# A change to a kernel

A Trainium2 kernel in raw Bass. Each change is traced through the code before it is run; then its result is given, and at the end why.

## The inputs

The reference program's inputs, by name, type and shape:

~~~text
r_X: float32 [16384, 39]
r_sparse_idx: int32 [16384, 26]
L0_rec_emb_tables: float32 [26, 10000, 64]
L0_rec_Wq: float32 [3, 64, 64]
L0_rec_Wk: float32 [3, 64, 64]
L0_rec_Wv: float32 [3, 64, 64]
L0_rec_Wres: float32 [3, 64, 64]
L0_rec_dnn_W1: float32 [1677, 256]
L0_rec_dnn_b1: float32 [256]
L0_rec_dnn_W2: float32 [256, 128]
L0_rec_dnn_b2: float32 [128]
L0_rec_out_W: float32 [1792, 1]
L0_rec_lin_W: float32 [39, 1]
L0_rec_lin_b: float32 [1]
~~~

## The kernel

This version passes the check below.

~~~python
import numpy as np
import concourse.bass as bass
from concourse import mybir
from contextlib import ExitStack
BATCH, FIELDS, DENSE, VOCAB, EMB = 16384, 26, 13, 10000, 64
HEADS, LAYERS, HIDDEN1, HIDDEN2 = 2, 3, 256, 128
FEATURES = FIELDS + DENSE
HD = EMB // HEADS
PE_ROWS = 128
FP = 32
PAIRS = 128
EXAMPLES = 2 * PAIRS
ITERATIONS = BATCH // EXAMPLES
CHUNK = 16
CHUNKS = PAIRS // CHUNK
QUADS = CHUNK // 4
BLOCKS = 4
COLS = CHUNK * FIELDS
QCOLS = 4 * FIELDS
UNITS = LAYERS * CHUNKS
PROJ, SCORE = 3, 2
FIRST = -PROJ - 2
TURN = CHUNKS - PROJ
VSLOTS = 4
TWINS = FIELDS // 2
PRODUCTS = 2 * (TWINS + 1)
DNN_SLOT, PER_SLOT = TURN, 4
H1_SLOT = DNN_SLOT + -(-PRODUCTS // PER_SLOT) - 1
L2_SLOT, X0_SLOT = H1_SLOT + 1, H1_SLOT + 2
FINAL_SLOT, SUM_SLOT, SIGMOID_SLOT = 2, 3, 4
def interacting_attention_recommender(nc, table, idx, offs, xt, wq, wk, wv, wr, w1, b1, w2, b2,
                                      ow_att, ow_dnn, lw, lb, out):
    fp32, fp32r, i32 = mybir.dt.float32, mybir.dt.float32r, mybir.dt.int32
    ALU = mybir.AluOpType
    ACT = mybir.ActivationFunctionType
    AX = mybir.AxisListType.X
    ctx = ExitStack()
    with ctx:
        def sb(name, shape, dt=fp32):
            return ctx.enter_context(nc.sbuf_tensor(name, shape, dt))
        def bank(name):
            return ctx.enter_context(nc.psum_tensor(name, [PE_ROWS, 512], fp32))
        def sem(name):
            return ctx.enter_context(nc.semaphore(name))
        w_att = sb("w_att", [PE_ROWS, LAYERS, 2, PE_ROWS])
        w_qk = sb("w_qk", [PE_ROWS, LAYERS, PE_ROWS])
        w_qk_parts = sb("w_qk_parts", [PE_ROWS, 2, LAYERS, PE_ROWS], fp32r)
        w1_emb = sb("w1_emb", [PE_ROWS, TWINS, HIDDEN1])
        w1_den = sb("w1_den", [DENSE, HIDDEN1])
        w2_sb = sb("w2_sb", [PE_ROWS, 2, HIDDEN2])
        b1_sb = sb("b1_sb", [PE_ROWS, 2])
        b2_sb = sb("b2_sb", [PE_ROWS, 1])
        ow_att_sb = sb("ow_att_sb", [PE_ROWS, FIELDS])
        ow_dnn_sb = sb("ow_dnn_sb", [PE_ROWS, 2, 2])
        lw_sb = sb("lw_sb", [FEATURES, 2, 2])
        lb_sb = sb("lb_sb", [2, 1])
        pick = sb("pick", [PE_ROWS, 2])
        ident = sb("ident", [PE_ROWS, PE_ROWS])
        idx_in = sb("idx_in", [QCOLS, PAIRS // 4 * 2], i32)
        offs_sb = sb("offs_sb", [QCOLS, 1], i32)
        idx_now = sb("idx_now", [QCOLS, PAIRS // 4 * 2], i32)
        rows = sb("rows", [QCOLS, PAIRS // 4, PE_ROWS])
        x0 = sb("x0", [PE_ROWS, CHUNKS, CHUNK, FP])
        x_dnn = sb("x_dnn", [PE_ROWS, TWINS, 2, CHUNKS, CHUNK])
        x = sb("x", [PE_ROWS, CHUNKS, CHUNK, FP])
        x_parts = sb("x_parts", [PE_ROWS, CHUNKS, 2, COLS], fp32r)
        high = [sb(f"high{i}", [PE_ROWS, COLS], fp32r) for i in range(2)]
        low = [sb(f"low{i}", [PE_ROWS, COLS], fp32r) for i in range(2)]
        high0 = [sb(f"high0_{i}", [PE_ROWS, COLS], fp32r) for i in range(2)]
        low0 = [sb(f"low0_{i}", [PE_ROWS, COLS], fp32r) for i in range(2)]
        q_sb = [sb(f"q_sb{i}", [PE_ROWS, CHUNK, FP]) for i in range(2)]
        k_bd = [sb(f"k_bd{i}", [PE_ROWS, CHUNK, BLOCKS, FIELDS]) for i in range(2)]
        v_sb = [sb(f"v_sb{i}", [PE_ROWS, QUADS, PE_ROWS]) for i in range(VSLOTS)]
        e_sb = [sb(f"e_sb{i}", [PE_ROWS, QUADS * BLOCKS, FIELDS]) for i in range(2)]
        pt_sb = sb("pt_sb", [PE_ROWS, QUADS * BLOCKS, FP])
        p_sb = sb("p_sb", [PE_ROWS, QUADS * BLOCKS, FP])
        pt_bd = [sb(f"pt_bd{i}", [PE_ROWS, QUADS * BLOCKS, 4, FP]) for i in range(2)]
        row_max = sb("row_max", [PE_ROWS, QUADS * BLOCKS])
        row_sum = sb("row_sum", [PE_ROWS, QUADS * BLOCKS])
        row_inv = sb("row_inv", [PE_ROWS, QUADS * BLOCKS])
        weighed = sb("weighed", [PE_ROWS, CHUNK, FIELDS])
        att_part = sb("att_part", [PE_ROWS, PAIRS])
        x_den = sb("x_den", [DENSE, 2, PAIRS])
        x_all = sb("x_all", [FEATURES, 2, PAIRS])
        h1 = sb("h1", [PE_ROWS, 2, 2, PAIRS])
        h2 = sb("h2", [PE_ROWS, 2, PAIRS])
        lin = sb("lin", [2, PAIRS])
        logit = sb("logit", [2, PAIRS])
        expneg = sb("expneg", [2, PAIRS])
        denom = sb("denom", [2, PAIRS])
        result = sb("result", [2, PAIRS])
        qk_ps = [bank("qk_ps0"), bank("qk_ps1")]
        v_ps, s_ps, o_ps, t_ps = (bank(n) for n in ("v_ps", "s_ps", "o_ps", "t_ps"))
        d_ps = [bank("d_ps0"), bank("d_ps1")]
        w_zeroed = sem("w_zeroed")
        buf_zeroed = sem("buf_zeroed")
        ident_ready = sem("ident_ready")
        att_w_loaded = sem("att_w_loaded")
        dnn_w_loaded = sem("dnn_w_loaded")
        offs_loaded = sem("offs_loaded")
        idx_loaded = sem("idx_loaded")
        w_parts_ready = sem("w_parts_ready")
        idx_ready = sem("idx_ready")
        gathered = [sem(f"gathered{c}") for c in range(CHUNKS)]
        x_den_loaded = sem("x_den_loaded")
        x_all_loaded = sem("x_all_loaded")
        xt_done = sem("xt_done")
        x0_ready = sem("x0_ready")
        low0_ready = sem("low0_ready")
        low_ready = sem("low_ready")
        parts_ready = [sem(f"parts_ready{c}") for c in range(CHUNKS)]
        qk_done, v_done = sem("qk_done"), sem("v_done")
        qk_ready, v_ready = sem("qk_ready"), sem("v_ready")
        s_done = sem("s_done")
        max_done, sub_done = sem("max_done"), sem("sub_done")
        exp_done = sem("exp_done")
        sum_done, inv_done, p_ready = sem("sum_done"), sem("inv_done"), sem("p_ready")
        pt_done = sem("pt_done")
        pt_ready = sem("pt_ready")
        o_done = sem("o_done")
        x_ready = sem("x_ready")
        weighed_done, att_done = sem("weighed_done"), sem("att_done")
        dnn_done = sem("dnn_done")
        h1_ready = sem("h1_ready")
        l2_done = sem("l2_done")
        h2_ready = sem("h2_ready")
        final_done = sem("final_done")
        lin_ready, logit_ready, expneg_ready = sem("lin_ready"), sem("logit_ready"), sem("expneg_ready")
        denom_ready, result_ready = sem("denom_ready"), sem("result_ready")
        stored = sem("stored")
        cleared, sp_cleared = sem("cleared"), sem("sp_cleared")
        def unit(it, s):
            n = it * UNITS + s
            return s % UNITS, n, not isinstance(n, int) or 0 <= n < ITERATIONS * UNITS
        def turn(it, s, back=0):
            i = it + (s // UNITS - back)
            return i, s >= 0 and (not isinstance(i, int) or 0 <= i < ITERATIONS)
        def wait(eng, semaphore, value):
            if not isinstance(value, int) or value > 0:
                eng.wait_ge(semaphore, value)
        def embedded(it, s, late):
            if 0 <= s - late - FIRST < CHUNKS and isinstance(it, int) and it == 0:
                yield 0, s - late - FIRST
            u = (s - late) % UNITS
            i, there = turn(it, s - late, back=-1)
            if there and X0_SLOT <= u < X0_SLOT + CHUNKS:
                yield i, u - X0_SLOT
        def inputs(it, s):
            return (it + s // UNITS) * ((LAYERS - 1) * CHUNKS) + (s % UNITS + 1)
        def over_slots(eng, slot):
            for s in range(FIRST, TURN):
                slot(0, s)
            with eng.Fori(0, ITERATIONS - 1) as it:
                for s in range(TURN, TURN + UNITS):
                    slot(it, s)
            for s in range(TURN, TURN + UNITS):
                slot(ITERATIONS - 1, s)
        DNN_LOADS = 16 * 14
        block = ctx.enter_context(nc.Block())
        @block.sync
        def _(sp):
            sp.dma_start(idx_in[:, :], idx[:, 0, :]).then_inc(idx_loaded, 16)
            sp.dma_start(offs_sb[:, :], offs).then_inc(offs_loaded, 16)
            halves = [slice(EMB * e, EMB * e + EMB) for e in range(2)]
            for half in halves:
                for kind, w in enumerate((wq, wk)):
                    sp.dma_start(w_qk[half, :, halves[kind]], w.rearrange("l f o -> f l o")).then_inc(att_w_loaded, 16)
            sp.wait_ge(w_zeroed, 3)
            for half in halves:
                for kind, w in enumerate((wv, wr)):
                    sp.dma_start(w_att[half, :, kind, half], w.rearrange("l f o -> f l o")).then_inc(att_w_loaded, 16)
            for e, half in enumerate(halves):
                sp.dma_start(w1_emb[half, :, :], w1[DENSE:, :].rearrange("(i t f) o -> t f i o", t=2, f=EMB)[e]).then_inc(dnn_w_loaded, 16)
                sp.dma_start(ow_att_sb[half, :], ow_att).then_inc(dnn_w_loaded, 16)
                sp.dma_start(ow_dnn_sb[:, e, e:e + 1], ow_dnn).then_inc(dnn_w_loaded, 16)
                sp.dma_start(lw_sb[:, e, e:e + 1], lw).then_inc(dnn_w_loaded, 16)
                sp.dma_start(lb_sb[e:e + 1, :], lb).then_inc(dnn_w_loaded, 16)
            sp.dma_start(w1_den[:, :], w1[0:DENSE, :]).then_inc(dnn_w_loaded, 16)
            sp.dma_start(x_den[:, :, :], xt[0, FIELDS:, :, :]).then_inc(x_den_loaded, 16)
            sp.dma_start(w2_sb[:, :, :], w2.rearrange("(k p) o -> p k o", p=PE_ROWS)).then_inc(dnn_w_loaded, 16)
            sp.dma_start(b1_sb[:, :], b1).then_inc(dnn_w_loaded, 16)
            sp.dma_start(b2_sb[:, :], b2).then_inc(dnn_w_loaded, 16)
            sp.dma_start(x_all[:, :, :], xt[0]).then_inc(x_all_loaded, 16)
            def move(c, of_high, of_low):
                for e, half in enumerate(halves):
                    sp.dma_start(x_parts[half, c, e, :].bitcast(fp32), of_high[half, :].bitcast(fp32)).then_inc(parts_ready[c], 16)
                    sp.dma_start(x_parts[halves[1 - e], c, e, :].bitcast(fp32), of_low[half, :].bitcast(fp32)).then_inc(parts_ready[c], 16)
            def slot(it, s):
                for i, c in embedded(it, s, 1):
                    wait(sp, low0_ready, i * CHUNKS + (c + 1))
                    sp.sem_inc(sp_cleared, 1)
                    move(c, high0[c % 2], low0[c % 2])
                u, n, there = unit(it, s - 1)
                if there and u < (LAYERS - 1) * CHUNKS:
                    wait(sp, low_ready, inputs(it, s - 1))
                    sp.sem_inc(sp_cleared, 1)
                    move(u % CHUNKS, high[u % 2], low[u % 2])
                i, there = turn(it, s, back=-1)
                if there and s % UNITS == H1_SLOT + 1:
                    wait(sp, dnn_done, i)
                    sp.sem_inc(sp_cleared, 1)
                    sp.dma_start(x_den[:, :, :], xt[i, FIELDS:, :, :]).then_inc(x_den_loaded, 16)
                if there and s % UNITS == TURN:
                    wait(sp, idx_ready, i)
                    sp.sem_inc(sp_cleared, 1)
                    sp.dma_start(idx_in[:, :], idx[:, i, :]).then_inc(idx_loaded, 16)
                i, there = turn(it, s, back=1)
                if there and s % UNITS == SIGMOID_SLOT:
                    wait(sp, result_ready, i + 1)
                    sp.sem_inc(sp_cleared, 1)
                    sp.dma_start(out[i], result[:, :]).then_inc(stored, 16)
                    if not isinstance(i, int) or i + 1 < ITERATIONS:
                        wait(sp, stored, (i + 1) * 16)
                        sp.sem_inc(sp_cleared, 1)
                        sp.dma_start(x_all[:, :, :], xt[i + 1]).then_inc(x_all_loaded, 16)
            over_slots(sp, slot)
            sp.wait_ge(stored, 16 * ITERATIONS)
        @block.gpsimd
        def _(pool):
            pool.memset(w_att[:, :, :, :], 0.0).then_inc(w_zeroed, 1)
            pool.memset(ow_dnn_sb[:, :, :], 0.0).then_inc(w_zeroed, 1)
            pool.memset(lw_sb[:, :, :], 0.0).then_inc(w_zeroed, 1)
            pool.memset(ident[:, :], 0.0).then_inc(ident_ready, 1)
            pool.wait_ge(ident_ready, 1)
            pool.affine_select(out=ident[:, :], in_=ident[:, :], compare_op=ALU.not_equal, fill=1.0,
                               base=0, pattern=[[-1, PE_ROWS]], channel_multiplier=1).then_inc(ident_ready, 1)
            pool.wait_ge(offs_loaded, 16)
            def gather(it, first):
                if not first:
                    for c in range(CHUNKS):
                        pool.wait_ge(gathered[c], it * (16 * 2 * QUADS))
                wait(pool, idx_loaded, (it + 1) * 16)
                pool.tensor_tensor(idx_now[:, :], idx_in[:, :], offs_sb[:, :].to_broadcast([QCOLS, PAIRS // 4 * 2]),
                                   ALU.add).then_inc(idx_ready, 1)
                pool.wait_ge(idx_ready, it + 1)
                pool.sem_inc(cleared, 1)
                for c in range(CHUNKS):
                    if not first:
                        pool.wait_ge(xt_done, it * CHUNKS + (c + 1 - CHUNKS))
                    pool.sem_inc(cleared, 1)
                    for g in range(c * QUADS, (c + 1) * QUADS):
                        for e in range(2):
                            pool.indirect_dma_start(
                                out=rows[:, g, EMB * e:EMB * e + EMB], out_offset=None, in_=table,
                                in_offset=bass.IndirectOffsetOnAxis(ap=idx_now[:, 2 * g + e:2 * g + e + 1], axis=0),
                            ).then_inc(gathered[c], 16)
            gather(0, True)
            with pool.Fori(1, ITERATIONS) as it:
                gather(it, False)
        @block.tensor
        def _(pe):
            def embed(it, c):
                wait(pe, gathered[c], (it + 1) * (16 * 2 * QUADS))
                wait(pe, x0_ready, it * CHUNKS + c)
                for g in range(QUADS):
                    last = pe.transpose(t_ps[:, g * QCOLS:(g + 1) * QCOLS], rows[:, c * QUADS + g, :], ident[0:QCOLS, 0:QCOLS])
                last.then_inc(xt_done, 1)
            pe.wait_ge(ident_ready, 2)
            pe.wait_ge(att_w_loaded, 16 * 8)
            pe.wait_ge(w_parts_ready, 2)
            def slot(it, s):
                u, n, there = unit(it, s + PROJ)
                if there:
                    l, c = divmod(u, CHUNKS)
                    src = x if l else x0
                    if l:
                        wait(pe, x_ready, n + (1 - CHUNKS))
                    else:
                        wait(pe, x0_ready, turn(it, s + PROJ)[0] * CHUNKS + (c + 1))
                    wait(pe, parts_ready[c], (turn(it, s + PROJ)[0] * LAYERS + (l + 1)) * 64)
                    wait(pe, qk_ready, n)
                    for part in range(2):
                        for e in range(2):
                            last = pe.matmul(qk_ps[e][:, 0:COLS], w_qk_parts[:, part, l, :], x_parts[:, c, e, :],
                                             start=part == 0, stop=part == 1)
                    last.then_inc(qk_done, 1)
                    wait(pe, v_ready, n)
                    for g in range(QUADS):
                        last = pe.matmul(v_ps[:, g * PE_ROWS:(g + 1) * PE_ROWS], src[:, c, 4 * g:4 * g + 4, :],
                                         w_att[:, l, 0, :], start=True, stop=True)
                    last.then_inc(v_done, 1)
                u, n, there = unit(it, s)
                if there:
                    l, c = divmod(u, CHUNKS)
                    src = x if l else x0
                    wait(pe, x_ready, n)
                    pe.matmul(o_ps[:, 0:COLS], w_att[:, l, 1, :], src[:, c, :, 0:FIELDS], start=True, stop=False,
                              skip_group_check=True)
                u = s % UNITS
                i, there = turn(it, s)
                if there and DNN_SLOT <= u <= H1_SLOT:
                    if u == DNN_SLOT:
                        pe.wait_ge(dnn_w_loaded, DNN_LOADS)
                        wait(pe, x0_ready, i * CHUNKS + CHUNKS)
                        wait(pe, x_den_loaded, (i + 1) * 16)
                    done = (u - DNN_SLOT) * PER_SLOT
                    for product in range(done, min(done + PER_SLOT, PRODUCTS)):
                        half, t = divmod(product, TWINS + 1)
                        hidden = slice(half * PE_ROWS, (half + 1) * PE_ROWS)
                        if t < TWINS:
                            last = pe.matmul(d_ps[half][:, 0:EXAMPLES], w1_emb[:, t, hidden],
                                             x_dnn[:, t, :, :, :].rearrange("p e c n -> p (e c n)"), start=t == 0, stop=False)
                        else:
                            last = pe.matmul(d_ps[half][:, 0:EXAMPLES], w1_den[:, hidden],
                                             x_den[:, :, :].rearrange("p e n -> p (e n)"), start=False, stop=True)
                    if u == H1_SLOT:
                        last.then_inc(dnn_done, 1)
                if there and u == L2_SLOT:
                    wait(pe, h1_ready, i + 1)
                    for k in range(2):
                        last = pe.matmul(t_ps[:, 0:EXAMPLES], w2_sb[:, k, :], h1[:, k, :, :], start=k == 0, stop=k == 1)
                    last.then_inc(l2_done, 1)
                for i, c in embedded(it, s, 0):
                    if s >= 0 and c == 0:
                        wait(pe, h2_ready, i)
                    embed(i, c)
                i, there = turn(it, s, back=1)
                if there and u == FINAL_SLOT:
                    wait(pe, x_all_loaded, (i + 1) * 16)
                    wait(pe, att_done, (i + 1) * CHUNKS)
                    wait(pe, h2_ready, i + 1)
                    if not isinstance(i, int) or i + 1 < ITERATIONS:
                        wait(pe, x0_ready, i * CHUNKS + 2 * CHUNKS)
                    pe.matmul(t_ps[0:2, PAIRS:2 * PAIRS], pick[:, :], att_part[:, :], start=True, stop=False)
                    for e in range(2):
                        pe.matmul(t_ps[0:2, PAIRS:2 * PAIRS], ow_dnn_sb[:, e, :], h2[:, e, :], start=False, stop=e == 1)
                    for e in range(2):
                        last = pe.matmul(t_ps[0:2, 0:PAIRS], lw_sb[:, e, :], x_all[:, e, :], start=e == 0, stop=e == 1)
                    last.then_inc(final_done, 1)
                u, n, there = unit(it, s + SCORE)
                if there:
                    wait(pe, qk_ready, n + 1)
                    wait(pe, sub_done, n)
                    for p in range(CHUNK):
                        g, a = divmod(p, 4)
                        last = pe.matmul(s_ps[FP * a:FP * a + FP, g * QCOLS:(g + 1) * QCOLS], q_sb[u % 2][:, p, :],
                                         k_bd[u % 2][:, p, :, :], start=True, stop=True)
                    last.then_inc(s_done, 1)
                u, n, there = unit(it, s)
                if there:
                    wait(pe, v_ready, n + 1)
                    wait(pe, pt_ready, n + 1)
                    for g in range(QUADS):
                        for b in range(BLOCKS):
                            last = pe.matmul(o_ps[FP * b:FP * b + FP, g * QCOLS:(g + 1) * QCOLS],
                                             v_sb[u % VSLOTS][:, g, HD * b:HD * b + HD],
                                             pt_bd[u % 2][:, g * BLOCKS + b, :, 0:FIELDS], start=False, stop=True,
                                             skip_group_check=True)
                    last.then_inc(o_done, 1)
            over_slots(pe, slot)
        @block.scalar
        def _(act):
            def embed(it, c):
                wait(act, xt_done, it * CHUNKS + (c + 1))
                if c >= 2:
                    wait(act, parts_ready[c - 2], (it * LAYERS + 1) * 64)
                act.activation(high0[c % 2][:, :], t_ps[:, 0:COLS], ACT.Copy)
                twins = t_ps[:, 0:COLS].rearrange("p (n i t) -> p t i n", t=2, i=TWINS)
                for e in range(2):
                    for t in range(2):
                        act.activation(x_dnn[EMB * t:EMB * t + EMB, :, e, c, :], twins[EMB * e:EMB * e + EMB, t, :, :], ACT.Copy)
                act.activation(x0[:, c, :, 0:FIELDS], t_ps[:, 0:COLS].rearrange("p (n f) -> p n f", f=FIELDS),
                               ACT.Copy).then_inc(x0_ready, 1)
            act.wait_ge(buf_zeroed, 5)
            def slot(it, s):
                u, n, there = unit(it, s + PROJ)
                if there:
                    wait(act, qk_done, n + 1)
                    wait(act, s_done, n - 1)
                    for e in range(2):
                        act.activation(q_sb[u % 2][EMB * e:EMB * e + EMB, :, 0:FIELDS],
                                       qk_ps[e][0:EMB, 0:COLS].rearrange("p (n f) -> p n f", f=FIELDS), ACT.Copy)
                    for b in range(BLOCKS):
                        e, h = divmod(b, HEADS)
                        keys = qk_ps[e][EMB + HD * h:EMB + HD * h + HD, 0:COLS].rearrange("p (n f) -> p n f", f=FIELDS)
                        last = act.activation(k_bd[u % 2][FP * b:FP * b + FP, :, b, :], keys, ACT.Copy)
                    last.then_inc(qk_ready, 1)
                    wait(act, v_done, n + 1)
                    wait(act, o_done, n + (1 - VSLOTS))
                    act.activation(v_sb[u % VSLOTS][:, :, :].rearrange("p g n -> p (g n)"), v_ps[:, :], ACT.Copy).then_inc(v_ready, 1)
                u, n, there = unit(it, s)
                if there:
                    c = u % CHUNKS
                    act.wait_ge(buf_zeroed, 10)
                    wait(act, o_done, n + 1)
                    if u < (LAYERS - 1) * CHUNKS:
                        if u >= 2:
                            l2, c2 = divmod(u - 2, CHUNKS)
                            wait(act, parts_ready[c2], (turn(it, s)[0] * LAYERS + (l2 + 2)) * 64)
                        act.activation(high[u % 2][:, :], o_ps[:, 0:COLS], ACT.Relu)
                    act.activation(x[:, c, :, 0:FIELDS], o_ps[:, 0:COLS].rearrange("p (n f) -> p n f", f=FIELDS),
                                   ACT.Relu).then_inc(x_ready, 1)
                i, there = turn(it, s)
                if there and u == H1_SLOT:
                    wait(act, dnn_done, i + 1)
                    act.wait_ge(dnn_w_loaded, DNN_LOADS)
                    for half in range(2):
                        last = act.activation(h1[:, half, :, :].rearrange("p e n -> p (e n)"), d_ps[half][:, 0:EXAMPLES],
                                              ACT.Relu, bias=b1_sb[:, half:half + 1])
                    last.then_inc(h1_ready, 1)
                if there and u == L2_SLOT:
                    wait(act, l2_done, i + 1)
                    act.activation(h2[:, :, :].rearrange("p e n -> p (e n)"), t_ps[:, 0:EXAMPLES], ACT.Relu,
                                   bias=b2_sb[:, 0:1]).then_inc(h2_ready, 1)
                for i, c in embedded(it, s, 0):
                    embed(i, c)
                i, there = turn(it, s, back=1)
                if there and u == FINAL_SLOT:
                    wait(act, final_done, i + 1)
                    act.activation(lin[:, :], t_ps[0:2, 0:PAIRS], ACT.Relu, bias=lb_sb[:, 0:1]).then_inc(lin_ready, 1)
                u, n, there = unit(it, s + SCORE)
                if there:
                    wait(act, sub_done, n + 1)
                    act.activation(e_sb[u % 2][:, :, :], e_sb[u % 2][:, :, :], ACT.Exp).then_inc(exp_done, 1)
                i, there = turn(it, s, back=1)
                if there and s % UNITS == SUM_SLOT:
                    wait(act, logit_ready, i + 1)
                    act.activation(expneg[:, :], logit[:, :], ACT.Exp, scale=-1.0).then_inc(expneg_ready, 1)
            over_slots(act, slot)
        @block.vector
        def _(dve):
            dve.memset(x0[:, :, :, :], 0.0).then_inc(buf_zeroed, 1)
            for t in q_sb:
                dve.memset(t[:, :, :], 0.0).then_inc(buf_zeroed, 1)
            for t in k_bd:
                dve.memset(t[:, :, :, :], 0.0).then_inc(buf_zeroed, 1)
            dve.memset(x[:, :, :, :], 0.0).then_inc(buf_zeroed, 1)
            dve.memset(p_sb[:, :, :], 0.0).then_inc(buf_zeroed, 1)
            for t in pt_bd:
                dve.memset(t[:, :, :, :], 0.0).then_inc(buf_zeroed, 1)
            dve.memset(pick[:, :], 0.0).then_inc(buf_zeroed, 1)
            dve.wait_ge(buf_zeroed, 10)
            for e in range(2):
                dve.memset(pick[EMB * e:EMB * e + EMB, e:e + 1], 1.0).then_inc(buf_zeroed, 1)
            dve.wait_ge(att_w_loaded, 16 * 8)
            dve.tensor_copy(w_qk_parts[:, 0, :, :], w_qk[:, :, :]).then_inc(w_parts_ready, 1)
            dve.wait_ge(w_parts_ready, 1)
            dve.tensor_tensor(w_qk_parts[:, 1, :, :], w_qk[:, :, :], w_qk_parts[:, 0, :, :].bitcast(fp32),
                              ALU.subtract).then_inc(w_parts_ready, 1)
            def split(whole, of_high, of_low):
                of = [t[:, :].rearrange("p (n f) -> p n f", f=FIELDS) for t in (of_low, of_high)]
                return dve.tensor_tensor(of[0], whole, of[1].bitcast(fp32), ALU.subtract)
            def spread(u, a):
                part = slice(FP * a, FP * a + FP)
                return dve.tensor_copy(pt_bd[u % 2][part, :, a, 0:FIELDS], pt_sb[part, :, 0:FIELDS])
            def slot(it, s):
                u1, n1, there1 = unit(it, s + SCORE)
                u2, n2, there2 = unit(it, s + SCORE - 1)
                wide = [PE_ROWS, QUADS * BLOCKS, FIELDS]
                scores = s_ps[:, 0:COLS].rearrange("p (m k) -> p m k", k=FIELDS)
                if there1:
                    wait(dve, s_done, n1 + 1)
                    dve.tensor_reduce(row_max[:, :], scores, AX, ALU.max).then_inc(max_done, 1)
                if there2:
                    wait(dve, p_ready, n2 + 1)
                    dve.transpose(pt_sb[:, :, :], p_sb[:, :, :]).then_inc(pt_done, 1)
                if there1:
                    wait(dve, max_done, n1 + 1)
                    dve.tensor_tensor(e_sb[u1 % 2][:, :, :], scores, row_max[:, :].unsqueeze(2).to_broadcast(wide),
                                      ALU.subtract).then_inc(sub_done, 1)
                if there2:
                    wait(dve, pt_done, n2 + 1)
                    wait(dve, o_done, n2 - 1)
                    for a in range(4):
                        last = spread(u2, a)
                    last.then_inc(pt_ready, 1)
                if there1:
                    e = e_sb[u1 % 2]
                    wait(dve, exp_done, n1 + 1)
                    dve.tensor_reduce(row_sum[:, :], e[:, :, :], AX, ALU.add).then_inc(sum_done, 1)
                    wait(dve, sum_done, n1 + 1)
                    dve.reciprocal(row_inv[:, :], row_sum[:, :]).then_inc(inv_done, 1)
                    wait(dve, inv_done, n1 + 1)
                    wait(dve, pt_ready, n1)
                    dve.tensor_tensor(p_sb[:, :, 0:FIELDS], e[:, :, :], row_inv[:, :].unsqueeze(2).to_broadcast(wide),
                                      ALU.mult).then_inc(p_ready, 1)
                u, n, there = unit(it, s - 1)
                if there and u < (LAYERS - 1) * CHUNKS:
                    wait(dve, x_ready, n + 1)
                    split(x[:, u % CHUNKS, :, 0:FIELDS], high[u % 2], low[u % 2]).then_inc(low_ready, 1)
                for i, c in embedded(it, s, 1):
                    wait(dve, x0_ready, i * CHUNKS + (c + 1))
                    split(x0[:, c, :, 0:FIELDS], high0[c % 2], low0[c % 2]).then_inc(low0_ready, 1)
                u, n, there = unit(it, s - 1)
                if there and u >= (LAYERS - 1) * CHUNKS:
                    c = u % CHUNKS
                    count = turn(it, s - 1)[0] * CHUNKS + (c + 1)
                    wait(dve, x_ready, n + 1)
                    dve.wait_ge(dnn_w_loaded, DNN_LOADS)
                    if c > 0:
                        wait(dve, att_done, count - 1)
                    dve.tensor_tensor(weighed[:, :, :], x[:, c, :, 0:FIELDS],
                                      ow_att_sb[:, :].unsqueeze(1).to_broadcast([PE_ROWS, CHUNK, FIELDS]),
                                      ALU.mult).then_inc(weighed_done, 1)
                    wait(dve, weighed_done, count)
                    dve.tensor_reduce(att_part[:, c * CHUNK:(c + 1) * CHUNK], weighed[:, :, :], AX, ALU.add).then_inc(att_done, 1)
                i, there = turn(it, s, back=1)
                if there and s % UNITS == SUM_SLOT:
                    wait(dve, lin_ready, i + 1)
                    dve.tensor_tensor(logit[:, :], t_ps[0:2, PAIRS:2 * PAIRS], lin[:, :], ALU.add).then_inc(logit_ready, 1)
                if there and s % UNITS == SIGMOID_SLOT:
                    wait(dve, expneg_ready, i + 1)
                    dve.tensor_scalar(denom[:, :], expneg[:, :], 1.0, None, ALU.add).then_inc(denom_ready, 1)
                    wait(dve, denom_ready, i + 1)
                    dve.reciprocal(result[:, :], denom[:, :]).then_inc(result_ready, 1)
            over_slots(dve, slot)
_NAMES = ["table", "idx", "offs", "xt", "wq", "wk", "wv", "wr", "w1", "b1", "w2", "b2", "ow_att", "ow_dnn", "lw", "lb"]
def kernel(**inputs):
    import concourse.bacc as _bacc
    from concourse.bass_utils import run_bass_kernel_spmd as _run
    g = {k.replace("L0_rec_", ""): np.asarray(v) for k, v in inputs.items()}
    idx = g["r_sparse_idx"].reshape(ITERATIONS, 2, PAIRS // 4, 4, FIELDS)
    att = FIELDS * EMB
    laid = {
        "table": g["emb_tables"].reshape(FIELDS * VOCAB, EMB),
        "idx": idx.transpose(3, 4, 0, 2, 1).reshape(QCOLS, ITERATIONS, PAIRS // 4 * 2),
        "offs": np.tile(np.arange(FIELDS, dtype=np.int32) * VOCAB, 4).reshape(QCOLS, 1),
        "xt": g["r_X"].reshape(ITERATIONS, 2, PAIRS, FEATURES).transpose(0, 3, 1, 2),
        "wq": g["Wq"], "wk": g["Wk"], "wv": g["Wv"], "wr": g["Wres"],
        "w1": g["dnn_W1"], "b1": g["dnn_b1"].reshape(2, PE_ROWS).T,
        "w2": g["dnn_W2"], "b2": g["dnn_b2"].reshape(HIDDEN2, 1),
        "ow_att": g["out_W"][:att].reshape(FIELDS, EMB).T, "ow_dnn": g["out_W"][att:],
        "lw": g["lin_W"], "lb": g["lin_b"].reshape(1, 1),
    }
    nc = _bacc.Bacc("TRN2", target_bir_lowering=False, num_devices=1)
    arrays, args = {}, []
    for name in _NAMES:
        a = np.ascontiguousarray(laid[name])
        arrays[f"in_{name}"] = a
        args.append(nc.dram_tensor(f"in_{name}", a.shape, mybir.dt.from_np(a.dtype), kind="ExternalInput").ap())
    out = nc.dram_tensor("out", (ITERATIONS, 2, PAIRS), mybir.dt.float32, kind="ExternalOutput").ap()
    interacting_attention_recommender(nc, *args, out)
    r = _run(nc, [arrays], core_ids=[0])
    return np.asarray(r.results[0]["out"]).reshape(BATCH, 1)
~~~

## The check

Each version is built for the chip and then run in the instruction-level simulator with its race detector on. The run must end, and the outputs must be finite and agree with the reference within bounds. A version can fail by a data race, a semaphore race, a deadlock, NaN or inf, wrong values, a read of memory that it has not written, or a refusal by the build. The simulator fills memory that was never written with NaN and refuses most reads of bytes that still belong to an earlier tile. The race detector takes semaphore waits and drains, with what follows from them, as order. Queue order serves between TensorE's matmuls and transposes, except in the row-tile case below; on another engine it does not order a compute instruction's write after an earlier compute instruction's read, whatever the distance. It also counts as data races, when nothing orders them, two engines on one PSUM bank and 32-partition quadrant, reads included; two matmuls from different row tiles of one tiling mode into one bank and quadrant; and two Pool instructions in which different Q7 cores both read or both write the same 16 partitions, the cores being counted from each operand's start partition. A wait on an engine's compute instruction covers its earlier compute instructions. Most reads of SBUF or PSUM bytes last written under another tensor's name are refused, padding included.

## Change 1, to the kernel above

~~~diff
--- before.py
+++ after.py
@@ -18,15 +18,18 @@
 COLS = CHUNK * FIELDS
 QCOLS = 4 * FIELDS
 UNITS = LAYERS * CHUNKS
-PROJ, SCORE = 3, 2
+PROJ, SCORE, PROB, SPREAD, VALUE = 4, 3, 2, 1, 1
 FIRST = -PROJ - 2
-TURN = CHUNKS - PROJ
-VSLOTS = 4
+TURN = CHUNKS - PROJ + 1
+VSLOTS = 3
+PSLOTS = 3
 TWINS = FIELDS // 2
 PRODUCTS = 2 * (TWINS + 1)
-DNN_SLOT, PER_SLOT = TURN, 4
+DNN_SLOT, PER_SLOT = TURN, 2
 H1_SLOT = DNN_SLOT + -(-PRODUCTS // PER_SLOT) - 1
-L2_SLOT, X0_SLOT = H1_SLOT + 1, H1_SLOT + 2
+X0_SLOT = (LAYERS - 1) * CHUNKS - PROJ + 1
+L2_SLOT = X0_SLOT + CHUNKS
+WEIGH = 2
 FINAL_SLOT, SUM_SLOT, SIGMOID_SLOT = 2, 3, 4
 def interacting_attention_recommender(nc, table, idx, offs, xt, wq, wk, wv, wr, w1, b1, w2, b2,
                                       ow_att, ow_dnn, lw, lb, out):
@@ -64,10 +67,10 @@
         x_dnn = sb("x_dnn", [PE_ROWS, TWINS, 2, CHUNKS, CHUNK])
         x = sb("x", [PE_ROWS, CHUNKS, CHUNK, FP])
         x_parts = sb("x_parts", [PE_ROWS, CHUNKS, 2, COLS], fp32r)
-        high = [sb(f"high{i}", [PE_ROWS, COLS], fp32r) for i in range(2)]
-        low = [sb(f"low{i}", [PE_ROWS, COLS], fp32r) for i in range(2)]
-        high0 = [sb(f"high0_{i}", [PE_ROWS, COLS], fp32r) for i in range(2)]
-        low0 = [sb(f"low0_{i}", [PE_ROWS, COLS], fp32r) for i in range(2)]
+        high = [sb(f"high{i}", [PE_ROWS, COLS], fp32r) for i in range(PSLOTS)]
+        low = [sb(f"low{i}", [PE_ROWS, COLS], fp32r) for i in range(PSLOTS)]
+        high0 = [sb(f"high0_{i}", [PE_ROWS, COLS], fp32r) for i in range(PSLOTS)]
+        low0 = [sb(f"low0_{i}", [PE_ROWS, COLS], fp32r) for i in range(PSLOTS)]
         q_sb = [sb(f"q_sb{i}", [PE_ROWS, CHUNK, FP]) for i in range(2)]
         k_bd = [sb(f"k_bd{i}", [PE_ROWS, CHUNK, BLOCKS, FIELDS]) for i in range(2)]
         v_sb = [sb(f"v_sb{i}", [PE_ROWS, QUADS, PE_ROWS]) for i in range(VSLOTS)]
@@ -78,7 +81,7 @@
         row_max = sb("row_max", [PE_ROWS, QUADS * BLOCKS])
         row_sum = sb("row_sum", [PE_ROWS, QUADS * BLOCKS])
         row_inv = sb("row_inv", [PE_ROWS, QUADS * BLOCKS])
-        weighed = sb("weighed", [PE_ROWS, CHUNK, FIELDS])
+        weighed = [sb(f"weighed{i}", [PE_ROWS, CHUNK, FIELDS]) for i in range(2)]
         att_part = sb("att_part", [PE_ROWS, PAIRS])
         x_den = sb("x_den", [DENSE, 2, PAIRS])
         x_all = sb("x_all", [FEATURES, 2, PAIRS])
@@ -106,6 +109,7 @@
         x_all_loaded = sem("x_all_loaded")
         xt_done = sem("xt_done")
         x0_ready = sem("x0_ready")
+        x_dnn_ready = sem("x_dnn_ready")
         low0_ready = sem("low0_ready")
         low_ready = sem("low_ready")
         parts_ready = [sem(f"parts_ready{c}") for c in range(CHUNKS)]
@@ -189,12 +193,12 @@
                 for i, c in embedded(it, s, 1):
                     wait(sp, low0_ready, i * CHUNKS + (c + 1))
                     sp.sem_inc(sp_cleared, 1)
-                    move(c, high0[c % 2], low0[c % 2])
+                    move(c, high0[c % PSLOTS], low0[c % PSLOTS])
                 u, n, there = unit(it, s - 1)
                 if there and u < (LAYERS - 1) * CHUNKS:
                     wait(sp, low_ready, inputs(it, s - 1))
                     sp.sem_inc(sp_cleared, 1)
-                    move(u % CHUNKS, high[u % 2], low[u % 2])
+                    move(u % CHUNKS, high[u % PSLOTS], low[u % PSLOTS])
                 i, there = turn(it, s, back=-1)
                 if there and s % UNITS == H1_SLOT + 1:
                     wait(sp, dnn_done, i)
@@ -225,6 +229,24 @@
             pool.affine_select(out=ident[:, :], in_=ident[:, :], compare_op=ALU.not_equal, fill=1.0,
                                base=0, pattern=[[-1, PE_ROWS]], channel_multiplier=1).then_inc(ident_ready, 1)
             pool.wait_ge(offs_loaded, 16)
+            def twin(it, c):
+                wait(pool, x0_ready, it * CHUNKS + (c + 1))
+                wait(pool, dnn_done, it)
+                pool.sem_inc(cleared, 1)
+                for e in range(2):
+                    twins = x0[EMB * e:EMB * e + EMB, c, :, 0:FIELDS].rearrange("p n (i t) -> p t i n", t=2)
+                    for t in range(2):
+                        last = pool.tensor_copy(x_dnn[EMB * t:EMB * t + EMB, :, e, c, :], twins[:, t, :, :])
+                last.then_inc(x_dnn_ready, 1)
+            def weigh(it, c):
+                wait(pool, x_ready, it * UNITS + ((LAYERS - 1) * CHUNKS + c + 1))
+                pool.wait_ge(dnn_w_loaded, DNN_LOADS)
+                if c >= 2:
+                    wait(pool, att_done, it * CHUNKS + (c - 1))
+                pool.sem_inc(cleared, 1)
+                pool.tensor_tensor(weighed[c % 2][:, :, :], x[:, c, :, 0:FIELDS],
+                                   ow_att_sb[:, :].unsqueeze(1).to_broadcast([PE_ROWS, CHUNK, FIELDS]),
+                                   ALU.mult).then_inc(weighed_done, 1)
             def gather(it, first):
                 if not first:
                     for c in range(CHUNKS):
@@ -245,8 +267,15 @@
                                 in_offset=bass.IndirectOffsetOnAxis(ap=idx_now[:, 2 * g + e:2 * g + e + 1], axis=0),
                             ).then_inc(gathered[c], 16)
             gather(0, True)
+            for c in range(CHUNKS):
+                twin(0, c)
             with pool.Fori(1, ITERATIONS) as it:
                 gather(it, False)
+                for c in range(CHUNKS):
+                    weigh(it - 1, c)
+                    twin(it, c)
+            for c in range(CHUNKS):
+                weigh(ITERATIONS - 1, c)
         @block.tensor
         def _(pe):
             def embed(it, c):
@@ -262,7 +291,6 @@
                 u, n, there = unit(it, s + PROJ)
                 if there:
                     l, c = divmod(u, CHUNKS)
-                    src = x if l else x0
                     if l:
                         wait(pe, x_ready, n + (1 - CHUNKS))
                     else:
@@ -274,6 +302,10 @@
                             last = pe.matmul(qk_ps[e][:, 0:COLS], w_qk_parts[:, part, l, :], x_parts[:, c, e, :],
                                              start=part == 0, stop=part == 1)
                     last.then_inc(qk_done, 1)
+                u, n, there = unit(it, s + VALUE)
+                if there:
+                    l, c = divmod(u, CHUNKS)
+                    src = x if l else x0
                     wait(pe, v_ready, n)
                     for g in range(QUADS):
                         last = pe.matmul(v_ps[:, g * PE_ROWS:(g + 1) * PE_ROWS], src[:, c, 4 * g:4 * g + 4, :],
@@ -291,7 +323,7 @@
                 if there and DNN_SLOT <= u <= H1_SLOT:
                     if u == DNN_SLOT:
                         pe.wait_ge(dnn_w_loaded, DNN_LOADS)
-                        wait(pe, x0_ready, i * CHUNKS + CHUNKS)
+                        wait(pe, x_dnn_ready, i * CHUNKS + CHUNKS)
                         wait(pe, x_den_loaded, (i + 1) * 16)
                     done = (u - DNN_SLOT) * PER_SLOT
                     for product in range(done, min(done + PER_SLOT, PRODUCTS)):
@@ -307,20 +339,18 @@
                         last.then_inc(dnn_done, 1)
                 if there and u == L2_SLOT:
                     wait(pe, h1_ready, i + 1)
+                    if not isinstance(i, int) or i + 1 < ITERATIONS:
+                        wait(pe, x0_ready, i * CHUNKS + 2 * CHUNKS)
                     for k in range(2):
                         last = pe.matmul(t_ps[:, 0:EXAMPLES], w2_sb[:, k, :], h1[:, k, :, :], start=k == 0, stop=k == 1)
                     last.then_inc(l2_done, 1)
                 for i, c in embedded(it, s, 0):
-                    if s >= 0 and c == 0:
-                        wait(pe, h2_ready, i)
                     embed(i, c)
                 i, there = turn(it, s, back=1)
                 if there and u == FINAL_SLOT:
                     wait(pe, x_all_loaded, (i + 1) * 16)
                     wait(pe, att_done, (i + 1) * CHUNKS)
                     wait(pe, h2_ready, i + 1)
-                    if not isinstance(i, int) or i + 1 < ITERATIONS:
-                        wait(pe, x0_ready, i * CHUNKS + 2 * CHUNKS)
                     pe.matmul(t_ps[0:2, PAIRS:2 * PAIRS], pick[:, :], att_part[:, :], start=True, stop=False)
                     for e in range(2):
                         pe.matmul(t_ps[0:2, PAIRS:2 * PAIRS], ow_dnn_sb[:, e, :], h2[:, e, :], start=False, stop=e == 1)
@@ -352,17 +382,17 @@
         def _(act):
             def embed(it, c):
                 wait(act, xt_done, it * CHUNKS + (c + 1))
-                if c >= 2:
-                    wait(act, parts_ready[c - 2], (it * LAYERS + 1) * 64)
-                act.activation(high0[c % 2][:, :], t_ps[:, 0:COLS], ACT.Copy)
-                twins = t_ps[:, 0:COLS].rearrange("p (n i t) -> p t i n", t=2, i=TWINS)
-                for e in range(2):
-                    for t in range(2):
-                        act.activation(x_dnn[EMB * t:EMB * t + EMB, :, e, c, :], twins[EMB * e:EMB * e + EMB, t, :, :], ACT.Copy)
+                if c >= PSLOTS:
+                    wait(act, parts_ready[c - PSLOTS], (it * LAYERS + 1) * 64)
+                act.activation(high0[c % PSLOTS][:, :], t_ps[:, 0:COLS], ACT.Copy)
                 act.activation(x0[:, c, :, 0:FIELDS], t_ps[:, 0:COLS].rearrange("p (n f) -> p n f", f=FIELDS),
                                ACT.Copy).then_inc(x0_ready, 1)
             act.wait_ge(buf_zeroed, 5)
             def slot(it, s):
+                u, n, there = unit(it, s + PROB)
+                if there:
+                    wait(act, sub_done, n + 1)
+                    act.activation(e_sb[u % 2][:, :, :], e_sb[u % 2][:, :, :], ACT.Exp).then_inc(exp_done, 1)
                 u, n, there = unit(it, s + PROJ)
                 if there:
                     wait(act, qk_done, n + 1)
@@ -375,6 +405,8 @@
                         keys = qk_ps[e][EMB + HD * h:EMB + HD * h + HD, 0:COLS].rearrange("p (n f) -> p n f", f=FIELDS)
                         last = act.activation(k_bd[u % 2][FP * b:FP * b + FP, :, b, :], keys, ACT.Copy)
                     last.then_inc(qk_ready, 1)
+                u, n, there = unit(it, s + VALUE)
+                if there:
                     wait(act, v_done, n + 1)
                     wait(act, o_done, n + (1 - VSLOTS))
                     act.activation(v_sb[u % VSLOTS][:, :, :].rearrange("p g n -> p (g n)"), v_ps[:, :], ACT.Copy).then_inc(v_ready, 1)
@@ -384,10 +416,10 @@
                     act.wait_ge(buf_zeroed, 10)
                     wait(act, o_done, n + 1)
                     if u < (LAYERS - 1) * CHUNKS:
-                        if u >= 2:
-                            l2, c2 = divmod(u - 2, CHUNKS)
+                        if u >= PSLOTS:
+                            l2, c2 = divmod(u - PSLOTS, CHUNKS)
                             wait(act, parts_ready[c2], (turn(it, s)[0] * LAYERS + (l2 + 2)) * 64)
-                        act.activation(high[u % 2][:, :], o_ps[:, 0:COLS], ACT.Relu)
+                        act.activation(high[u % PSLOTS][:, :], o_ps[:, 0:COLS], ACT.Relu)
                     act.activation(x[:, c, :, 0:FIELDS], o_ps[:, 0:COLS].rearrange("p (n f) -> p n f", f=FIELDS),
                                    ACT.Relu).then_inc(x_ready, 1)
                 i, there = turn(it, s)
@@ -408,12 +440,7 @@
                 if there and u == FINAL_SLOT:
                     wait(act, final_done, i + 1)
                     act.activation(lin[:, :], t_ps[0:2, 0:PAIRS], ACT.Relu, bias=lb_sb[:, 0:1]).then_inc(lin_ready, 1)
-                u, n, there = unit(it, s + SCORE)
-                if there:
-                    wait(act, sub_done, n + 1)
-                    act.activation(e_sb[u % 2][:, :, :], e_sb[u % 2][:, :, :], ACT.Exp).then_inc(exp_done, 1)
-                i, there = turn(it, s, back=1)
-                if there and s % UNITS == SUM_SLOT:
+                if there and u == SUM_SLOT:
                     wait(act, logit_ready, i + 1)
                     act.activation(expneg[:, :], logit[:, :], ACT.Exp, scale=-1.0).then_inc(expneg_ready, 1)
             over_slots(act, slot)
@@ -440,12 +467,10 @@
             def split(whole, of_high, of_low):
                 of = [t[:, :].rearrange("p (n f) -> p n f", f=FIELDS) for t in (of_low, of_high)]
                 return dve.tensor_tensor(of[0], whole, of[1].bitcast(fp32), ALU.subtract)
-            def spread(u, a):
-                part = slice(FP * a, FP * a + FP)
-                return dve.tensor_copy(pt_bd[u % 2][part, :, a, 0:FIELDS], pt_sb[part, :, 0:FIELDS])
             def slot(it, s):
                 u1, n1, there1 = unit(it, s + SCORE)
-                u2, n2, there2 = unit(it, s + SCORE - 1)
+                u2, n2, there2 = unit(it, s + SPREAD)
+                u3, n3, there3 = unit(it, s + PROB)
                 wide = [PE_ROWS, QUADS * BLOCKS, FIELDS]
                 scores = s_ps[:, 0:COLS].rearrange("p (m k) -> p m k", k=FIELDS)
                 if there1:
@@ -453,6 +478,7 @@
                     dve.tensor_reduce(row_max[:, :], scores, AX, ALU.max).then_inc(max_done, 1)
                 if there2:
                     wait(dve, p_ready, n2 + 1)
+                    wait(dve, pt_ready, n2)
                     dve.transpose(pt_sb[:, :, :], p_sb[:, :, :]).then_inc(pt_done, 1)
                 if there1:
                     wait(dve, max_done, n1 + 1)
@@ -462,38 +488,33 @@
                     wait(dve, pt_done, n2 + 1)
                     wait(dve, o_done, n2 - 1)
                     for a in range(4):
-                        last = spread(u2, a)
+                        part = slice(FP * a, FP * a + FP)
+                        last = dve.tensor_copy(pt_bd[u2 % 2][part, :, a, 0:FIELDS], pt_sb[part, :, 0:FIELDS])
                     last.then_inc(pt_ready, 1)
-                if there1:
-                    e = e_sb[u1 % 2]
-                    wait(dve, exp_done, n1 + 1)
+                if there3:
+                    e = e_sb[u3 % 2]
+                    wait(dve, exp_done, n3 + 1)
                     dve.tensor_reduce(row_sum[:, :], e[:, :, :], AX, ALU.add).then_inc(sum_done, 1)
-                    wait(dve, sum_done, n1 + 1)
-                    dve.reciprocal(row_inv[:, :], row_sum[:, :]).then_inc(inv_done, 1)
-                    wait(dve, inv_done, n1 + 1)
-                    wait(dve, pt_ready, n1)
-                    dve.tensor_tensor(p_sb[:, :, 0:FIELDS], e[:, :, :], row_inv[:, :].unsqueeze(2).to_broadcast(wide),
-                                      ALU.mult).then_inc(p_ready, 1)
                 u, n, there = unit(it, s - 1)
                 if there and u < (LAYERS - 1) * CHUNKS:
                     wait(dve, x_ready, n + 1)
-                    split(x[:, u % CHUNKS, :, 0:FIELDS], high[u % 2], low[u % 2]).then_inc(low_ready, 1)
+                    split(x[:, u % CHUNKS, :, 0:FIELDS], high[u % PSLOTS], low[u % PSLOTS]).then_inc(low_ready, 1)
+                if there3:
+                    wait(dve, sum_done, n3 + 1)
+                    dve.reciprocal(row_inv[:, :], row_sum[:, :]).then_inc(inv_done, 1)
                 for i, c in embedded(it, s, 1):
                     wait(dve, x0_ready, i * CHUNKS + (c + 1))
-                    split(x0[:, c, :, 0:FIELDS], high0[c % 2], low0[c % 2]).then_inc(low0_ready, 1)
-                u, n, there = unit(it, s - 1)
+                    split(x0[:, c, :, 0:FIELDS], high0[c % PSLOTS], low0[c % PSLOTS]).then_inc(low0_ready, 1)
+                if there3:
+                    wait(dve, inv_done, n3 + 1)
+                    wait(dve, pt_done, n3)
+                    dve.tensor_tensor(p_sb[:, :, 0:FIELDS], e[:, :, :], row_inv[:, :].unsqueeze(2).to_broadcast(wide),
+                                      ALU.mult).then_inc(p_ready, 1)
+                u, n, there = unit(it, s - WEIGH)
                 if there and u >= (LAYERS - 1) * CHUNKS:
                     c = u % CHUNKS
-                    count = turn(it, s - 1)[0] * CHUNKS + (c + 1)
-                    wait(dve, x_ready, n + 1)
-                    dve.wait_ge(dnn_w_loaded, DNN_LOADS)
-                    if c > 0:
-                        wait(dve, att_done, count - 1)
-                    dve.tensor_tensor(weighed[:, :, :], x[:, c, :, 0:FIELDS],
-                                      ow_att_sb[:, :].unsqueeze(1).to_broadcast([PE_ROWS, CHUNK, FIELDS]),
-                                      ALU.mult).then_inc(weighed_done, 1)
-                    wait(dve, weighed_done, count)
-                    dve.tensor_reduce(att_part[:, c * CHUNK:(c + 1) * CHUNK], weighed[:, :, :], AX, ALU.add).then_inc(att_done, 1)
+                    wait(dve, weighed_done, turn(it, s - WEIGH)[0] * CHUNKS + (c + 1))
+                    dve.tensor_reduce(att_part[:, c * CHUNK:(c + 1) * CHUNK], weighed[c % 2][:, :, :], AX, ALU.add).then_inc(att_done, 1)
                 i, there = turn(it, s, back=1)
                 if there and s % UNITS == SUM_SLOT:
                     wait(dve, lin_ready, i + 1)
~~~

### Trace

1. The diff, hunk by hunk.
- Constants: `PROJ` 4, `SCORE` 3, `PROB` 2, `SPREAD` and `VALUE` 1. With `CHUNKS`=8 and `UNITS`=24: `FIRST`=-6, `TURN`=5, `H1_SLOT`=5+14-1=18, `X0_SLOT`=13, `L2_SLOT`=21. `VSLOTS` and `PSLOTS` are 3.
- Buffers: `high`, `low`, `high0`, `low0` get three copies, `weighed` two, `v_sb` three; semaphore `x_dnn_ready` is new.
- SP: `move` indexes by `PSLOTS`.
- Pool: new `twin` (copies `x0` to `x_dnn`) and `weigh` (`x` times `ow_att_sb`), called around `gather`.
- PE: V moves to `VALUE`; the DNN waits `x_dnn_ready`; the L2 product takes the `x0_ready` wait; the `h2_ready` wait before embedding goes.
- ACT: `x_dnn` writes go, Exp moves to the head of the slot, V evacuation moves.
- DVE: softmax is spread over three slots; the weighting multiply leaves, its reduce stays but moves to `s - WEIGH`.

2. Space. Growth is 4*1664 (parts) + 1664 (`weighed`) - 2048 (`v_sb`) = 6272 B. Large tensors: weights, `ident` and indices about 24064, `rows` 16384, `x0` 16384, `x_dnn` 13312, `x` 16384, `x_parts` 26624, parts 19968, q 4096, k 13312, v 6144, e 3328, `pt_sb` and `p_sb` 4096, `pt_bd` 16384, `weighed` 3328, the rest about 8500. That is about 192,300 B against about 208 KiB. It fits.

3. Slot ranges. The loop runs s=5..28 for it=0..62. The largest unit is 62*24+28+4=1520, below 1536. Embedding covers s=13..20, the split and move s=14..21, the L2 product s=21, final s=26, sum 27, sigmoid 28. No embed falls outside i=it+1≤63.

4. Softmax. Does `e_sb[u1 % 2]` get overwritten while the multiply of unit n-2 reads it? At slot n-3 the transpose first waits `p_ready` for n2=n-2, count n-1, so the multiply is complete. `row_max` is rewritten after `s_done` n+1, and PE's score waited `sub_done` n. `pt_sb` is guarded by `wait(dve, pt_ready, n2)`, `p_sb` by `wait(dve, pt_done, n3)`. `row_sum` is rewritten after the previous slot's `inv_done` wait, `row_inv` after the `p_ready` wait of the transpose. Exp of unit n, at slot n-2, waits `sub_done` n+1 from DVE slot n-3. All counts agree.

5. V and projection. `v_sb[u % 3]` for n needs o of n-3, count n-2, and the line is `n + (1 - VSLOTS)`. 24 is a multiple of 3, so the slot index carries over between iterations. `q_sb` of n waits `s_done` n-1, covering score n-2, which PE issues at slot n-5. No cycle appears: PE's score at slot n-3 needs `qk_ready` from ACT slot n-4.

6. Parts. `high[u % 3]` at u≥3 waits the parts of u-3. For u=0 of the next iteration, PE's projections of layers 1 and 2 waited the earlier `parts_ready` counts, and ACT follows PE through `o_done`. `high0` is the same with c-3. DVE's `low` write follows ACT's wait through `x_ready` or `x0_ready`.

7. `t_ps`. L2 at slot 21 waits `x0_ready` i*8+16, given by ACT at slot 20. Final at 26 waits `h2_ready`. Is the next embed, slot 13 of the following iteration, ordered after DVE's read of `t_ps` at slot 27? PE slots in between wait `pt_ready` from later DVE slots, which cover it. ACT's `lin` read precedes DVE's through `lin_ready`, so the bank is not read by two engines at once.

8. Pool against other engines. `x[c]` read by `weigh` (iteration it) is overwritten by ACT at slot 24+c. DVE's reduce at slot 18+c waits `weighed_done`, and ACT's `o_done` there rests on `pt_ready` from DVE slot 23+c, which is later. `weighed[c % 2]` is guarded by `att_done` c-1 for c≥2, and for c=0,1 by `x_ready` of unit 16+c a turn later. `x_dnn` is guarded by `wait(pool, dnn_done, it)`, and PE waits for 8 more increments. The `x0` overwrite at slot 13 follows PE slot 5's `x_dnn_ready` wait.

9. Can Pool's serial order deadlock? `weigh(it-1,1)` sits behind `twin(it,0)`, which needs `dnn_done` from PE slot 18. DVE wants `weighed_done` of chunk 1 at slot 19. PE's DNN at slot 18 needs nothing from DVE slot 19. Later, `twin(it,7)` needs x0 from slot 20 and `weigh(it-1,7)` needs slot 23, with DVE waiting at 25. It moves on.

10. Operands of `twin`: in and out are both [64,13,16], all SBUF; `twins[:, t, :, :]` matches the removed ACT layout. Values are right. GpSimd never touches PSUM here.

11. Pool against itself. The check counts cores from each operand's start partition. `twin` has operands that start at 64 with 64 partitions: for e=1 the source `x0[64:128]` is read by cores 0..3, so core 0 reads partitions 64-79. For t=1 the destination `x_dnn[64:128]` is written by cores 0..3. Among the four copies of one `twin` the assignment agrees: a block at 64 always falls to core 0.

12. Do other Pool instructions assign 64-79 differently? `weigh` spans 128 partitions: core 4 reads `x` and writes `weighed` at 64-79. The add in `gather` spans `QCOLS`=104 partitions: core 4 reads `idx_in` and writes `idx_now` at 64-79. So `twin` next to either has different cores reading, and writing, the same 16 partitions. Is there a semaphore between them?

13. First meeting: `twin(0,0)` after the memsets and `gather(0)`. The first three memsets are covered by `w_zeroed`, then the loads, then PE, then `x0_ready`; the memset of `ident` and the select by `ident_ready`; the add by `pool.wait_ge(idx_ready, it + 1)`. Ordered.

14. Second meeting: `twin(0,7)` then `gather(1)`. The waits are `gathered[c]` ≥ 1*64, met by iteration 0's DMAs, and `idx_loaded` ≥ 32. SP issues that load at s=5 after `low_ready` of unit 4 and `idx_ready` 1. Nothing in that chain waits `x_dnn_ready`; PE first does so at slot 5, after the slot-4 work that unit 4 needed. So the add is not ordered after `twin(0,7)`.

15. Third meeting: `weigh(0,0)` then `twin(1,0)`. The waits are `x0_ready` ≥ 9 (slot 13) and `dnn_done` ≥ 1 (PE slot 18, before that slot's score and o). PE by then rests on DVE up to about slot 17, while the consumer of `weighed_done` is DVE slot 18. Pool never waits `weighed_done` or `x_dnn_ready` itself. The Trainium skill's GPSIMD engine reference states that consecutive Pool instructions are no barrier between the Q7 cores and that a core starts N+1 as soon as its own share of N ends. Core 0 can take 64-79 for `twin` while core 4 is still there for `weigh`. The pair is unordered, and recurs every chunk.

16. Weighing. The cross-engine waits, counts, slots and space close. What stays open is Pool against Pool: 64-partition operands starting at 64 beside 128- and 104-partition ones, with no completion wait between. It is met at `twin(0,7)` against the add of `gather(1)`, and again at each `weigh`/`twin` pair. The forecast is a data race reported by the detector.

Verdict before the run: it fails with a data race (chance of passing: 10 in 100).

### Result

The version failed with a data race.

~~~text
RaceCondition: Serialization hazard (Pool instruction with Q7 core 4 reading SBUF partitions 64-79 then Pool instruction with Q7 core 0 reading SBUF partitions 64-79): the earlier instruction completes at semaphore $110 >= 128 and engine Pool has only waited for $110 >= 0 when the current instruction issues; two Q7 cores both reading, or both writing, the same 16 SBUF partitions at the same time can corrupt data and hang the Pool engine (seen on trn2 hardware). Make the Pool engine wait for the earlier instruction's completion before it issues the current one.
Earlier instruction:
I-526 :  PL DMACopy out=[dt.float32@rows_set+960:[[4096, 104], [1, 64]]] in=[dt.float32@in_table_set:[[64, 260000], [1, 64]], dt.int32@idx_now_set+15:[[64, 104], [1, 1]], R[Pool_last_index_524]] queue=qPoolDynamic mode=Copy oob_is_err=True cce_op=AluOpType.bypass single_packet=False ant_dge_precooked=False  update:S[gathered1]+=16
Current instruction:
I-681 :  PL TensorCopy out=[dt.float32@x_dnn_set+128:[[3328, 64], [256, 13], [1, 16]]] in=[dt.float32@x0_set+262144:[[4096, 64], [2, 13], [32, 16]]] 
~~~

## Trying a fix

The earlier instruction is the gather of chunk 1 with g=7, e=1: `idx_now` column 15, `rows` offset 960. Its index operand covers 104 partitions from 0, so core 4 reads 64-79. The current one is `twin(0, 0)`, e=1, t=0: its source `x0` starts at 262144/4096 = partition 64, so core 0 reads 64-79. `gathered[1]` completes at 16*2*4 = 128, but `twin` waits only for `x0_ready`, which rests on chunk 0's gathers. The new `twin(0, c)` calls set it off. Pool must wait for every gather before any `twin`; the end of `gather` serves both calls. The same slip stands between `twin` and the following `weigh` or index add, and between `weigh` and `twin`, so each must also await its own completion.

~~~diff
--- before.py
+++ after.py
@@ -239,4 +239,5 @@
                         last = pool.tensor_copy(x_dnn[EMB * t:EMB * t + EMB, :, e, c, :], twins[:, t, :, :])
                 last.then_inc(x_dnn_ready, 1)
+                wait(pool, x_dnn_ready, it * CHUNKS + (c + 1))
             def weigh(it, c):
                 wait(pool, x_ready, it * UNITS + ((LAYERS - 1) * CHUNKS + c + 1))
@@ -248,4 +249,5 @@
                                    ow_att_sb[:, :].unsqueeze(1).to_broadcast([PE_ROWS, CHUNK, FIELDS]),
                                    ALU.mult).then_inc(weighed_done, 1)
+                wait(pool, weighed_done, it * CHUNKS + (c + 1))
             def gather(it, first):
                 if not first:
@@ -267,4 +269,6 @@
                                 in_offset=bass.IndirectOffsetOnAxis(ap=idx_now[:, 2 * g + e:2 * g + e + 1], axis=0),
                             ).then_inc(gathered[c], 16)
+                for c in range(CHUNKS):
+                    pool.wait_ge(gathered[c], (it + 1) * (16 * 2 * QUADS))
             gather(0, True)
             for c in range(CHUNKS):
~~~

Every change of core assignment on Pool now has a completion wait: gathers before `weigh` or `twin`, then each of those before the next. The four copies inside one `twin` agree on cores. The waits count work that Pool has already issued, so they add no dependence on a later slot and no cycle. Space is unchanged. What remains is a wrong count at the loop boundary or a second fault in the respread softmax or buffers, which a recount did not find. Chance of passing: 85 in 100.

The patched version passed the check.

The run confirms that the patched version ends with correct values and no reported race; it was not run on a chip. The patch cures the fault. No run tested the hunks singly. The try's "or index add" is false: the add was already ordered through `idx_loaded`. There, between the prologue's `twin` calls and between the closing `weigh` calls, the new wait is superfluous; `gather`'s opening waits now repeat its closing ones. Given up: `twin` and `weigh` overlapping unfinished gathers; for `weigh`, whose operands start at partition 0 like the index operand, that overlap was allowed.

## Why change 1 failed

By the check's rule, an indirect DMA counts as an unfinished Pool instruction, index read included, until a Pool wait or an explicit drain of Pool implies its full count. Before the change, the next Pool compute was the add, which also starts at partition 0 and stands behind the `gathered[c]` waits.

On a chip the program is exposed too: the message cites trn2 hardware, and the GPSIMD reference says consecutive Pool instructions are no barrier between cores. Actual damage: not run.

The trace in hindsight. Steps 11, 12 and 15 found the right mechanism, but the trace missed the reported pair.

Step 13, "Ordered.", is false. Of `gather(0)` it tested only the add and left out the 64 gathers; those of chunk 1 are unordered with `twin(0, 0)`.

Step 14, "≥ 1*64", should be 128. Its "Nothing in that chain waits `x_dnn_ready`" is also false. Unit 4's split follows DVE slot 5's `s_done` 9, and PE issues that score after slot 5's `x_dnn_ready` 8. So the add of `gather(1)` is ordered.

Step 16, "It is met at `twin(0,7)` against the add of `gather(1)`", falls with it.

The `weigh(0,0)`/`twin(1,0)` pair of step 15 holds by the code; the failing version stopped before reaching it. The patched version closes it with `wait(pool, weighed_done, it * CHUNKS + (c + 1))`. The failing version was built and reached the simulator, so step 2's "It fits" held. The patched version ended with Pool's serial order kept and waits added to it, which agrees with step 9's "It moves on."

To carry over. When compute instructions are added to the Pool queue, count the cores of each operand from its start partition and compare them with every Pool instruction that may still be unfinished, indirect DMAs and their index operands included. Wherever different cores would both read, or both write, the same 16 SBUF partitions, require a Pool wait that implies the full completion count of the earlier instruction, or an explicit drain of Pool.
